# Filler matmuls on TensorE between the xn transposes and the projection, aimed at unused PSUM columns

A Trainium2 kernel in raw Bass, reviewed for correctness before it was run.

## The reference

~~~python
import numpy as np
import jax
import jax.numpy as jnp
def _softmax(x, axis=-1):
    return jax.nn.softmax(x, axis=axis)
def _gelu(x):
    return jax.nn.gelu(x, approximate=True)
def _silu(x):
    return jax.nn.silu(x)
def _sigmoid(x):
    return jax.nn.sigmoid(x)
def _layernorm(x, axis=-1, eps=1e-05):
    m = jnp.mean(x, axis=axis, keepdims=True)
    v = jnp.var(x, axis=axis, keepdims=True)
    return (x - m) / jnp.sqrt(v + eps)
def _scatter_add(tgt, idx, src, axis=0):
    return tgt.at[idx].add(src)
def _segment_sum(src, seg, n):
    return jax.ops.segment_sum(src, seg, n)
kernel_name = 'mk_adj_ffn_d1_adj_r2_af7ca8'
def setup_inputs(seed: int=0):
    np.random.seed(seed)
    _w = jnp.asarray
    def _rec_inputs():
        import jax
        import jax.numpy as jnp
        _gk = jax.random.key(seed)
        x = 7.22e-05 + 1 * jax.random.normal(jax.random.fold_in(_gk, 1), (16, 512, 128), jnp.float32)
        _w = (1.0 + jnp.arange(512, dtype=jnp.float32)) ** (-0.5)
        _w = _w / _w.mean()
        _pij = jnp.clip(0.00390625 * _w[:, None] * _w[None, :], 0.0, 1.0)
        _a = jax.random.uniform(jax.random.fold_in(_gk, 2), (16, 512, 512)) < _pij
        adj = _a.astype(jnp.int32)
        return (x, adj)
    x, adj = _rec_inputs()
    def _L0_gnn_setup():
        import jax, jax.numpy as jnp
        import numpy as np
        B, N, IN_F, OUT_F = (32, 512, 128, 128)
        ALPHA = 0.2
        NEG_INF = -9000000000000000.0
        key = jax.random.key(seed)
        k1, k2, k3, k4 = jax.random.split(key, 4)
        h = jax.random.normal(k1, (B, N, IN_F), dtype=jnp.float32)
        adj = jax.random.randint(k2, (B, N, N), 0, 2, dtype=jnp.int32)
        W = jax.random.normal(k3, (OUT_F, IN_F), dtype=jnp.float32) * 0.05
        a = jax.random.normal(k4, (1, 2 * OUT_F), dtype=jnp.float32) * 0.05
        return {'h': h, 'adj': adj, 'W': W, 'a': a}
    _L0_gnn_all = _L0_gnn_setup()
    _L0_gnn_in = {k: v for k, v in _L0_gnn_all.items() if k in ('W', 'a')}
    del _L0_gnn_all
    def _L0_ffn_setup():
        import math
        import jax, jax.numpy as jnp
        import numpy as np
        CAPACITY_FACTOR = 1.25
        TOP_K = 2
        LN_EPS = 1e-05
        def _layer_norm(x, gamma, beta):
            mu = jnp.mean(x, axis=-1, keepdims=True)
            var = jnp.var(x, axis=-1, keepdims=True)
            return (x - mu) * jax.lax.rsqrt(var + LN_EPS) * gamma + beta
        key = jax.random.key(seed)
        ks = jax.random.split(key, 4)
        B, S, D, F, E = (8, 2048, 128, 256, 8)
        x = jax.random.normal(ks[0], (B, S, D), dtype=jnp.float32)
        Wr = jax.random.normal(ks[1], (D, E), dtype=jnp.float32) / np.sqrt(D)
        br = jnp.zeros((E,), jnp.float32)
        W1 = jax.random.normal(ks[2], (E, D, F), dtype=jnp.float32) / np.sqrt(D)
        b1 = jnp.zeros((E, F), jnp.float32)
        W2 = jax.random.normal(ks[3], (E, F, D), dtype=jnp.float32) / np.sqrt(F)
        b2 = jnp.zeros((E, D), jnp.float32)
        gamma = jnp.ones((D,), jnp.float32)
        beta = jnp.zeros((D,), jnp.float32)
        return {'x': x, 'Wr': Wr, 'br': br, 'W1': W1, 'b1': b1, 'W2': W2, 'b2': b2, 'gamma': gamma, 'beta': beta}
    _L0_ffn_all = _L0_ffn_setup()
    _L0_ffn_in = {k: v for k, v in _L0_ffn_all.items() if k in ('Wr', 'br', 'W1', 'b1', 'W2', 'b2', 'gamma', 'beta')}
    del _L0_ffn_all
    return {'x': x, 'adj': adj, 'L0_gnn_W': _L0_gnn_in['W'], 'L0_gnn_a': _L0_gnn_in['a'], 'L0_ffn_Wr': _L0_ffn_in['Wr'], 'L0_ffn_br': _L0_ffn_in['br'], 'L0_ffn_W1': _L0_ffn_in['W1'], 'L0_ffn_b1': _L0_ffn_in['b1'], 'L0_ffn_W2': _L0_ffn_in['W2'], 'L0_ffn_b2': _L0_ffn_in['b2'], 'L0_ffn_gamma': _L0_ffn_in['gamma'], 'L0_ffn_beta': _L0_ffn_in['beta']}
def reference(x, adj, L0_gnn_W, L0_gnn_a, L0_ffn_Wr, L0_ffn_br, L0_ffn_W1, L0_ffn_b1, L0_ffn_W2, L0_ffn_b2, L0_ffn_gamma, L0_ffn_beta):
    import jax
    import jax.numpy as jnp
    def _L0_gnn_ref(h, adj, W, a):
        import jax, jax.numpy as jnp
        import numpy as np
        B, N, IN_F, OUT_F = (32, 512, 128, 128)
        ALPHA = 0.2
        NEG_INF = -9000000000000000.0
        Wh = jnp.einsum('bni,oi->bno', h, W)
        a1 = a[0, :OUT_F]
        a2 = a[0, OUT_F:]
        si = Wh @ a1
        sj = Wh @ a2
        e = jax.nn.leaky_relu(si[:, :, None] + sj[:, None, :], negative_slope=ALPHA)
        attention = jnp.where(adj > 0, e, NEG_INF)
        attention = jax.nn.softmax(attention, axis=-1)
        h_prime = jnp.einsum('bij,bjo->bio', attention, Wh)
        return jax.nn.elu(h_prime)
    def _L0_ffn_ref(x, Wr, br, W1, b1, W2, b2, gamma, beta):
        import math
        import jax, jax.numpy as jnp
        import numpy as np
        CAPACITY_FACTOR = 1.25
        TOP_K = 2
        LN_EPS = 1e-05
        def _layer_norm(x, gamma, beta):
            mu = jnp.mean(x, axis=-1, keepdims=True)
            var = jnp.var(x, axis=-1, keepdims=True)
            return (x - mu) * jax.lax.rsqrt(var + LN_EPS) * gamma + beta
        B, S, D = x.shape
        E = Wr.shape[1]
        N = B * S
        K = TOP_K
        logits = jnp.mean(x, axis=1) @ Wr + br
        routing_weights = jax.nn.softmax(logits, axis=-1)
        capacity = float(math.ceil(N * CAPACITY_FACTOR / E))
        expected_loads = routing_weights.sum(axis=0) * (N / B)
        scale = jnp.where(expected_loads > capacity, capacity / expected_loads, 1.0)
        routing_weights = jax.nn.softmax(routing_weights * scale, axis=-1)
        rw_tok = jnp.broadcast_to(routing_weights[:, None, :], (B, S, E)).reshape(N, E)
        top_w, top_i = jax.lax.top_k(rw_tok, K)
        top_w = jax.nn.softmax(top_w, axis=-1)
        xf = x.reshape(N, D)
        h = jax.nn.gelu(jnp.einsum('nd,edf->enf', xf, W1) + b1[:, None, :], approximate=False)
        y = jnp.einsum('enf,efd->end', h, W2) + b2[:, None, :]
        w_dense = jnp.zeros((N, E), x.dtype).at[jnp.arange(N)[:, None], top_i].add(top_w)
        out = jnp.einsum('ne,end->nd', w_dense, y).reshape(B, S, D)
        out = _layer_norm(out + x, gamma, beta)
        return out
    x = x + _L0_gnn_ref(_layernorm(x, axis=-1), adj, L0_gnn_W, L0_gnn_a)
    x = x + _L0_ffn_ref(_layernorm(x, axis=-1), L0_ffn_Wr, L0_ffn_br, L0_ffn_W1, L0_ffn_b1, L0_ffn_W2, L0_ffn_b2, L0_ffn_gamma, L0_ffn_beta)
    return x
_drawn_inputs = setup_inputs
def setup_inputs(seed=0):
    import zlib
    import numpy as np
    out = dict(_drawn_inputs(seed))
    spreads = {'L0_ffn_br': (0.0, 0.1),
     'L0_ffn_b1': (0.0, 0.381),
     'L0_ffn_b2': (0.0, 0.28),
     'L0_ffn_gamma': (1.0, 0.2),
     'L0_ffn_beta': (0.0, 0.1)}
    factors = {}
    for name, (base, spread) in spreads.items():
        noise = np.random.default_rng([zlib.crc32(name.encode()), seed]).standard_normal(out[name].shape)
        drawn = base * np.exp(spread * noise) if base else spread * noise
        out[name] = jnp.asarray(drawn.astype(out[name].dtype))
    for name, factor in factors.items():
        out[name] = (out[name] * factor).astype(out[name].dtype)
    return out
~~~

## The kernel before

This version passed the check below.

Parts that the change does not touch are left out, as marked.

~~~python
from contextlib import ExitStack
import concourse.bass as bass
from concourse import mybir
F32 = mybir.dt.float32
BF16 = mybir.dt.bfloat16
I32 = mybir.dt.int32
U32 = mybir.dt.uint32
ALU = mybir.AluOpType
ACT = mybir.ActivationFunctionType
AX_X = mybir.AxisListType.X
P = 128
MASKED = float(2**53)
ALPHA = 0.2
LN_EPS = 1e-5
CAPACITY_FACTOR = 1.25
TOP_K = 2
def batch_at(half, n):
    h = half + n // 2
    return 2 * h + n % 2, h, n % 2
def gat_moe_kernel(nc, x, adj, gnn_w, gnn_a, w_router, b_router, w1, b1, w2, b2, gamma, beta, out):
    B, N, D = x.shape
    E, _, F = w1.shape
    T = N // P
    FC = F // P
    KC = TOP_K * FC
    WHX = D + 2
    BANK = 512
    assert D == P and N == BANK and T * T == 16 and B % 2 == 0 and B >= 8 and KC == 4
    capacity = float(-(-int(B * N * CAPACITY_FACTOR) // E))
    x_dram = x.rearrange("b (p t) d -> b p t d", t=T)
    out_dram = out.rearrange("b (p t) d -> b p t d", t=T)
    adj_dram = adj.rearrange("b (p t) j -> b p t j", t=T)
    with ExitStack() as ctx:
        def sb(name, shape, dt=F32):
            return ctx.enter_context(nc.sbuf_tensor(name, shape, dt))
        def psum(name, shape, dt=F32):
            return ctx.enter_context(nc.psum_tensor(name, shape, dt))
        def sem(name):
            return ctx.enter_context(nc.semaphore(name))
        x_all = sb("x_all", [P, B, T * D])
        x1b_all = sb("x1b_all", [P, B, T * D])
        x2t_all = sb("x2t_all", [P, B, N])
        x2_sum = sb("x2_sum", [P, B])
        ident = sb("ident", [P, P])
        ones = sb("ones", [P, P])
        minus_half = sb("minus_half", [P, T])
        gnn_w_sb = sb("gnn_w_sb", [P, D])
        a_src = sb("a_src", [P, 1])
        a_dst = sb("a_dst", [P, 1])
        a_dst_wide = sb("a_dst_wide", [P, P])
        wh_weights = sb("wh_weights", [P, D + 1])
        dst_weights = sb("dst_weights", [P, P])
        beta_less_one = sb("beta_less_one", [P, D])
        gamma_bc = sb("gamma_bc", [P, D])
        adj_sb = [sb(f"adj_sb{i}", [P, T, N], I32) for i in range(2)]
        mask = sb("mask", [P, T, N], BF16)
        xn = sb("xn", [P, T, D])
        xnt = sb("xnt", [P, N])
        whx = [sb(f"whx{i}", [P, T, WHX]) for i in range(2)]
        masked_dst = sb("masked_dst", [P, T, N])
        leaky = sb("leaky", [P, T, N])
        logit = sb("logit", [P, T, N])
        prob_t = sb("prob_t", [P, T, N])
        dst_max = sb("dst_max", [P, T])
        z_max = sb("z_max", [P, T])
        row_max = sb("row_max", [P, T])
        shift_pos = sb("shift_pos", [P, T])
        shift_neg = sb("shift_neg", [P, T])
        inv_sum = sb("inv_sum", [P, T])
        h_att = sb("h_att", [P, T, D])
        h_exp = sb("h_exp", [P, T * D])
        x1_part = sb("x1_part", [P, T * D])
        x1s = [sb(f"x1s{i}", [P, T * D]) for i in range(2)]
        x2s = [sb(f"x2s{i}", [P, T * D]) for i in range(2)]
        bn1 = sb("bn1", [P, T, 6])
        mv1 = [sb(f"mv1_{i}", [P, T, 2]) for i in range(2)]
        veps1 = sb("veps1", [P, T])
        rstd1 = [sb(f"rstd1_{i}", [P, T]) for i in range(2)]
        mr1 = sb("mr1", [P, T])
        nb1 = [sb(f"nb1_{i}", [P, T]) for i in range(2)]
        bn2 = sb("bn2", [P, T, 6])
        mv2 = [sb(f"mv2_{i}", [P, T, 2]) for i in range(2)]
        nm2 = sb("nm2", [P, T])
        veps2 = sb("veps2", [P, T])
        rstd2 = sb("rstd2", [P, T])
        bn3 = sb("bn3", [P, T, 6])
        mv3 = [sb(f"mv3_{i}", [P, T, 2]) for i in range(2)]
        veps3 = sb("veps3", [P, T])
        rstd3 = [sb(f"rstd3_{i}", [P, T]) for i in range(2)]
        wr_sb = sb("wr_sb", [P, E])
        br_sb = sb("br_sb", [B, E])
        b1_sb = sb("b1_sb", [E, F])
        b2_sb = sb("b2_sb", [E, D])
        expert_iota = sb("expert_iota", [B, E])
        r_logit = sb("r_logit", [B, E])
        r_scaled = sb("r_scaled", [B, E])
        r_exp = sb("r_exp", [B, E])
        r_weight = sb("r_weight", [B, E])
        r_scale = sb("r_scale", [B, E])
        r_s1 = sb("r_s1", [B, 4])
        r_s2 = sb("r_s2", [B, 4])
        top_val = sb("top_val", [B, 8])
        top_idx = sb("top_idx", [B, 8], U32)
        top_idxf = sb("top_idxf", [B, 8])
        top_w = sb("top_w", [B, 4])
        onehot = sb("onehot", [B, TOP_K, E])
        w_dense = sb("w_dense", [B, E])
        w_diag = sb("w_diag", [B, B, TOP_K])
        idx_diag = sb("idx_diag", [B, B, TOP_K])
        onehot_t = sb("onehot_t", [E, B, TOP_K])
        w_dense_t = sb("w_dense_t", [E, B])
        expert_row = sb("expert_row", [1, B * TOP_K], I32)
        gate_bc = sb("gate_bc", [P, B * TOP_K])
        b1_sel = sb("b1_sel", [P, FC, B * TOP_K])
        b2_mix = adj_sb[0][:].rearrange("p t n -> p (t n)").bitcast(F32).rearrange("p (b d) -> p b d", d=D)
        w1s = [sb(f"w1s{i}", [P, TOP_K, F]) for i in range(2)]
        w2r = [sb(f"w2r{i}", [P, TOP_K, FC, D]) for i in range(2)]
        w2s = [sb(f"w2s{i}", [P, TOP_K, FC, D]) for i in range(2)]
        hidden = [masked_dst, leaky]
        spare = [buf[:].rearrange("p t (u n) -> p (t u) n", u=N // P)[:, q * T:(q + 1) * T, :].rearrange("p t d -> p (t d)")
                 for buf in (logit, prob_t) for q in range(T)]
        x2b, zs, out_sb, zg = spare[0:2], spare[2:4], spare[4:6], spare[6]
        banks = psum("banks", [P, 8, BANK])
        tr_ps = banks[:, 0, :]
        dst_ps = banks[:, 1, :]
        wh_ps = banks[:, 2:4, :].rearrange("p b (u n) -> p (b u) n", u=2)
        lt_ps = [banks[:, 4, :], banks[:, 5, :]]
        av_ps = banks[:, 6:8, :].rearrange("p b (u n) -> p (b u) n", u=2)
        r_ps = banks[:, 0, :]
        r2_ps = banks[:, 1, :]
        b2_ps = banks[:, 4:8, :].rearrange("p b (u d) -> p (b u) d", d=D)
        hid_ps = [banks[:, i, :] for i in range(4)]
        y_ps = [banks[:, 4, :], banks[:, 5, :]]
        s_x = [sem("x_loaded0"), sem("x_loaded1")]
        s_adj = [sem("adj_loaded0"), sem("adj_loaded1")]
        s_gw = sem("gnn_weights_loaded")
        s_rw = sem("router_weights_loaded")
        s_gb = sem("gamma_beta_loaded")
        s_const = sem("pool_constants")
        s_ident = sem("identity_zeroed")
        s_dconst = sem("vector_constants")
        s_prep_ps = sem("gnn_weights_in_psum")
        s_prep = sem("gnn_weights_ready")
        s_bn1 = sem("bn1_stats")
        s_mv1 = sem("mean_var1")
        s_pch1 = sem("norm1_chain")
        s_pch2 = sem("norm2_chain")
        s_pch3 = sem("norm3_chain")
        s_rstd1 = sem("rstd1_ready")
        s_xn = sem("xn_ready")
        s_xt_ps = sem("xn_transposed")
        s_xt = sem("xnt_ready")
        s_wh_ps = sem("wh_in_psum")
        s_wh = sem("whx_ready")
        s_dst = sem("dst_in_psum")
        s_mask = sem("mask_ready")
        s_md = sem("masked_dst_ready")
        s_dch = sem("vector_chain")
        s_shift = sem("shifts_ready")
        s_leaky = sem("leaky_ready")
        s_logit = sem("logit_ready")
        s_lt = sem("logits_transposed")
        s_prob = sem("probs_ready")
        s_av = sem("attended")
        s_inv = sem("inverse_sums_ready")
        s_hatt = sem("h_att_ready")
        s_hexp = sem("h_exp_ready")
        s_x1 = sem("x1_ready")
        s_bn2 = sem("bn2_stats")
        s_mv2 = sem("mean_var2")
        s_x2 = sem("x2_ready")
        s_x1b = sem("x1b_ready")
        s_x2t_ps = sem("x2_transposed")
        s_x2t = sem("x2t_ready")
        s_x2k = [sem("x2_kept0"), sem("x2_kept1")]
        s_rps = sem("router_psum")
        s_rdve = sem("router_vector")
        s_ract = sem("router_scalar")
        s_idx = sem("expert_row_ready")
        s_b2mix = sem("b2_mix_ready")
        s_w1 = [sem("w1_loaded0"), sem("w1_loaded1")]
        s_w2r = [sem("w2_loaded0"), sem("w2_loaded1")]
        s_hid_ps = sem("hidden_in_psum")
        s_hid = sem("hidden_ready")
        s_w2 = sem("w2_scaled")
        s_x2b = sem("x2b_ready")
        s_y = sem("y_in_psum")
        s_z = sem("z_ready")
        s_bn3 = sem("bn3_stats")
        s_mv3 = sem("mean_var3")
        s_rstd3 = sem("rstd3_ready")
        s_zg = sem("zg_ready")
        s_o = sem("out_ready")
        s_store = [sem("out_stored0"), sem("out_stored1")]
        def pipeline(engine, step, first, last, lead, lag):
            lo = first + lead + (first + lead) % 2
            hi = last - lag + 1
            hi -= hi % 2
            for i in range(first, lo):
                step(0, i)
            with engine.Fori(lo // 2, hi // 2) as half:
                step(half, 0)
                step(half, 1)
            for i in range(hi, last + 1):
                step(0, i)
        def in_range(half, n):
            return not isinstance(half, int) or 0 <= 2 * half + n < B
        s_met = {e.engine: sem(f"waits_met_{name}") for name, e in
                 (("sync", nc.sync), ("gpsimd", nc.gpsimd), ("vector", nc.vector))}
        router_steps = {}
        FIRST, LAST = -2, B + 1
        LEAD, LAG = 6, 4
        def waits_met(engine):
            engine.sem_inc(s_met[engine.engine], 1)
        block = ctx.enter_context(nc.Block())
        @block.sync
        def _(sp):
            def load_x(half, n):
                b, h, par = batch_at(half, n)
                if not isinstance(half, int) or b >= 2:
                    sp.wait_ge(s_x[par], 16 * h)
                    waits_met(sp)
                sp.dma_start(x_all[:, b, :].rearrange("p (t d) -> p t d", t=T), x_dram[b]).then_inc(s_x[par], 16)
            def load_adj(half, n):
                b, h, par = batch_at(half, n)
                if not isinstance(half, int) or b >= 2:
                    sp.wait_ge(s_mask, b - 1)
                    waits_met(sp)
                sp.dma_start(adj_sb[par][:], adj_dram[b]).then_inc(s_adj[par], 16)
            load_x(0, 0)
            sp.dma_start(gnn_w_sb[:], gnn_w).then_inc(s_gw, 16)
            sp.dma_start(a_src[:], gnn_a[0:1, 0:D].rearrange("a d -> d a")).then_inc(s_gw, 16)
            sp.dma_start(a_dst[:], gnn_a[0:1, D:2 * D].rearrange("a d -> d a")).then_inc(s_gw, 16)
            load_adj(0, 0)
            load_x(0, 1)
            load_adj(0, 1)
            sp.dma_start(beta_less_one[:], beta.rearrange("(a d) -> a d", a=1).to_broadcast([P, D])).then_inc(s_gb, 16)
            sp.dma_start(gamma_bc[:], gamma.rearrange("(a d) -> a d", a=1).to_broadcast([P, D])).then_inc(s_gb, 16)
            sp.dma_start(wr_sb[:], w_router).then_inc(s_rw, 16)
            sp.dma_start(br_sb[:], b_router.rearrange("(a e) -> a e", a=1).to_broadcast([B, E])).then_inc(s_rw, 16)
            sp.dma_start(b1_sb[:], b1).then_inc(s_rw, 16)
            sp.dma_start(b2_sb[:], b2).then_inc(s_rw, 16)
            load_x(0, 2)
            load_x(0, 3)
            def step(half, n):
                if in_range(half, n + 2) and not (isinstance(half, int) and 2 * half + n + 2 < 2):
                    load_adj(half, n + 2)
                if in_range(half, n + 4) and not (isinstance(half, int) and 2 * half + n + 4 < 4):
                    load_x(half, n + 4)
                if in_range(half, n - 2):
                    b, h, par = batch_at(half, n - 2)
                    sp.wait_ge(s_x2, T * b + T)
                    sp.wait_ge(s_x1, 2 * b + 2)
                    waits_met(sp)
                    sp.dma_start(x_all[:, b, :], x2s[par][:]).then_inc(s_x2k[par], 16)
            pipeline(sp, step, FIRST, LAST, LEAD, LAG + 2)
            def load_experts(half, n):
                b, h, par = batch_at(half, n)
                e0 = sp.value_load(expert_row[0:1, bass.ds(b * TOP_K, 1)], min_val=0, max_val=E - 1)
                e1 = sp.value_load(expert_row[0:1, bass.ds(b * TOP_K + 1, 1)], min_val=0, max_val=E - 1)
                if not isinstance(half, int) or b >= 2:
                    sp.wait_ge(s_hid_ps, KC * (b - 1))
                    waits_met(sp)
                for k, e in enumerate((e0, e1)):
                    sp.dma_start(w1s[par][:, k, :], w1[e]).then_inc(s_w1[par], 16)
                if not isinstance(half, int) or b >= 2:
                    sp.wait_ge(s_w2, TOP_K * (b - 1))
                    waits_met(sp)
                for k, e in enumerate((e0, e1)):
                    sp.dma_start(w2r[par][:, k, :, :], w2[e].rearrange("(c p) d -> p c d", p=P)).then_inc(s_w2r[par], 16)
            sp.wait_ge(s_idx, 1)
            load_experts(0, 0)
            load_experts(0, 1)
# ... lines 274 to 278 left out
        def _(pool):
            count = [0]
            nc.gpsimd.memset(ident[:], 0.0).then_inc(s_ident, 1)
            pool.wait_ge(s_ident, 1)
            nc.gpsimd.affine_select(out=ident[:], in_=ident[:], compare_op=ALU.not_equal, fill=1.0, base=0,
                                    pattern=[[-1, P]], channel_multiplier=1).then_inc(s_const, 1)
            nc.gpsimd.memset(minus_half[:], -0.5).then_inc(s_const, 1)
            nc.gpsimd.iota(expert_iota[:], pattern=[[1, E]], base=0, channel_multiplier=0,
                           allow_small_or_imprecise_dtypes=True).then_inc(s_const, 1)
            pool.wait_ge(s_const, 3)
            def norm1_scalars(half, n):
# ... lines 290 to 364 left out
        def _(dve):
# ... lines 366 to 534 left out
            for k in range(TOP_K):
                link(nc.vector.tensor_scalar(idx_diag[:, :, k], ident[0:B, 0:B], top_idxf[:, k:k + 1], None, ALU.mult))
            router_steps["indexed"] = rc[0]
            link(nc.vector.tensor_tensor(top_w[:, 0:1], top_val[:, 1:2], top_val[:, 0:1], ALU.subtract))
# ... lines 539 to 544 left out
            for k in range(TOP_K):
                link(nc.vector.tensor_scalar(onehot[:, k, :], expert_iota[:], top_idxf[:, k:k + 1], None, ALU.is_equal))
                link(nc.vector.tensor_scalar(w_diag[:, :, k], ident[0:B, 0:B], top_w[:, 2 + k:3 + k], None, ALU.mult))
            link(nc.vector.tensor_scalar(w_dense[:], onehot[:, 0, :], top_w[:, 2:3], None, ALU.mult))
            link(nc.vector.scalar_tensor_tensor(out=w_dense[:], in0=onehot[:, 1, :], scalar=top_w[:, 3:4],
# ... lines 550 to 591 left out
                if not isinstance(half, int) or b >= 1:
                    dve.wait_ge(s_o, T * b)
                for t in range(T):
                    tile = slice(t * D, (t + 1) * D)
                    nc.vector.scalar_tensor_tensor(out=zg[:, tile], in0=zs[par][:, tile], scalar=mv3[par][:, t, 0:1],
                                                   in1=gamma_bc[:], op0=ALU.subtract, op1=ALU.mult).then_inc(s_zg, 1)
                dve.wait_ge(s_rstd3, b + 1)
                if not isinstance(half, int) or b >= 2:
                    dve.wait_ge(s_store[par], 16 * h)
                for t in range(T):
                    tile = slice(t * D, (t + 1) * D)
                    dve.wait_ge(s_zg, T * b + t + 1)
                    nc.vector.scalar_tensor_tensor(out=out_sb[par][:, tile], in0=zg[:, tile],
                                                   scalar=rstd3[par][:, t:t + 1],
                                                   in1=x1b_all[:, b, t * D:(t + 1) * D], op0=ALU.mult,
                                                   op1=ALU.add).then_inc(s_o, 1)
            dve.wait_ge(s_gb, 32)
            dve.wait_ge(s_x1b, B)
            def step2(half, n):
                if in_range(half, n + 1):
                    scale_w2(half, n + 1)
                if in_range(half, n - 1):
                    finish(half, n - 1)
                if in_range(half, n):
                    stats3(half, n)
            scale_w2(0, 0)
            pipeline(dve, step2, 0, B, 4, 2)
        @block.scalar
        def _(act):
            act.wait_ge(s_gw, 48)
            nc.scalar.copy(a_dst_wide[:], a_dst[:, 0:1].to_broadcast([P, P])).then_inc(s_prep, 1)
            act.wait_ge(s_prep_ps, 1)
            nc.scalar.copy(wh_weights[:, 0:D + 1], tr_ps[:, 0:D + 1]).then_inc(s_prep, 1)
            nc.scalar.copy(dst_weights[:], dst_ps[:, 0:P]).then_inc(s_prep, 1)
            def norm1(half, n):
                b, h, par = batch_at(half, n)
                act.wait_ge(s_rstd1, 2 * b + 2)
                if not isinstance(half, int) or b >= 1:
                    act.wait_ge(s_xt_ps, b)
                for t in range(T):
                    nc.scalar.activation(xn[:, t, :], x_all[:, b, t * D:(t + 1) * D], ACT.Identity,
                                         bias=nb1[par][:, t:t + 1], scale=rstd1[par][:, t:t + 1]).then_inc(s_xn, 1)
            def copy_xnt(half, n):
                b, h, par = batch_at(half, n)
                act.wait_ge(s_xt_ps, b + 1)
                if not isinstance(half, int) or b >= 1:
                    act.wait_ge(s_dst, b)
                nc.scalar.copy(xnt[:], tr_ps).then_inc(s_xt, 1)
            def copy_wh(half, n):
                b, h, par = batch_at(half, n)
                act.wait_ge(s_wh_ps, b + 1)
                if isinstance(half, int) and b < 2:
                    act.wait_ge(s_dconst, 3)
                if not isinstance(half, int) or b >= 2:
                    act.wait_ge(s_av, T * (b - 1))
                    act.wait_ge(s_dch, 4 * (b - 1))
                nc.scalar.copy(whx[par][:, :, 0:D + 1], wh_ps[:, :, 0:D + 1]).then_inc(s_wh, 1)
            def leaky_part(half, n):
                b, h, par = batch_at(half, n)
                act.wait_ge(s_dch, 4 * b + 4)
                if not isinstance(half, int) or b >= 1:
                    act.wait_ge(s_logit, T * b)
                for t in range(T):
                    nc.scalar.activation(leaky[:, t, :], masked_dst[:, t, :], ACT.Identity,
                                         bias=shift_neg[:, t:t + 1], scale=ALPHA).then_inc(s_leaky, 1)
            def normalize(half, n):
                b, h, par = batch_at(half, n)
                act.wait_ge(s_inv, b + 1)
                if not isinstance(half, int) or b >= 1:
                    act.wait_ge(s_hexp, b)
                    act.wait_ge(s_x1, 2 * b)
                for t in range(T):
                    nc.scalar.activation(h_att[:, t, :], av_ps[:, t, 0:D], ACT.Copy,
                                         scale=inv_sum[:, t:t + 1]).then_inc(s_hatt, 1)
            def exp_h(half, n):
                b, h, par = batch_at(half, n)
                act.wait_ge(s_hatt, T * b + T)
                if not isinstance(half, int) or b >= 1:
                    act.wait_ge(s_x1, 2 * b)
                nc.scalar.activation(h_exp[:], h_att[:].rearrange("p t d -> p (t d)"), ACT.Exp).then_inc(s_hexp, 1)
            def probs(half, n):
                b, h, par = batch_at(half, n)
                for t in range(T):
                    act.wait_ge(s_lt, T * b + t + 1)
                    if not isinstance(half, int) or b >= 1:
                        act.wait_ge(s_av, T * (b - 1) + t + 1)
                    nc.scalar.activation(prob_t[:, t, :], lt_ps[t % 2], ACT.Exp).then_inc(s_prob, 1)
            def copy_x2t(half, n):
                b, h, par = batch_at(half, n)
                act.wait_ge(s_x2t_ps, b + 1)
                nc.scalar.activation(x2t_all[:, b, :], tr_ps, ACT.Copy,
                                     accum_out=x2_sum[:, bass.ds(b, 1)]).then_inc(s_x2t, 1)
            def step(half, n):
                if in_range(half, n + 1):
                    norm1(half, n + 1)
                if in_range(half, n - 1):
                    normalize(half, n - 1)
                if in_range(half, n + 1):
                    copy_xnt(half, n + 1)
                if in_range(half, n):
                    leaky_part(half, n)
                if in_range(half, n - 1):
                    exp_h(half, n - 1)
                if in_range(half, n + 1):
                    copy_wh(half, n + 1)
                if in_range(half, n):
                    probs(half, n)
                if in_range(half, n - 2):
                    copy_x2t(half, n - 2)
            pipeline(act, step, FIRST, LAST, LEAD, LAG)
            act.wait_ge(s_rdve, 3)
            nc.scalar.activation(r_exp[:], r_logit[:], ACT.Exp, bias=r_s1[:, 1:2]).then_inc(s_ract, 1)
            act.wait_ge(s_rdve, 12)
            nc.scalar.activation(r_exp[:], r_scaled[:], ACT.Exp, bias=r_s2[:, 1:2]).then_inc(s_ract, 1)
            act.wait_ge(s_rdve, router_steps["indexed"] + 1)
            nc.scalar.activation(top_w[:, 1:2], top_w[:, 0:1], ACT.Exp).then_inc(s_ract, 1)
            act.wait_ge(s_ract, 3)
            nc.scalar.activation(r_exp[:], r_logit[:], ACT.Gelu).then_inc(s_ract, 1)
            act.wait_ge(s_rdve, router_steps["selected"])
            def step2(half, n):
                if in_range(half, n):
                    b, h, par = batch_at(half, n)
                    if not isinstance(half, int) or b >= 2:
                        act.wait_ge(s_y, b - 1)
                    for kc in range(KC):
                        k, c = kc // FC, kc % FC
                        act.wait_ge(s_hid_ps, KC * b + kc + 1)
                        nc.scalar.activation(hidden[par][:, kc, :], hid_ps[kc], ACT.Gelu,
                                             bias=b1_sel[:, c, bass.ds(b * TOP_K + k, 1)]).then_inc(s_hid, 1)
                if in_range(half, n - 2):
                    b, h, par = batch_at(half, n - 2)
                    act.wait_ge(s_o, T * b + T)
                    act.dma_start(out_dram[b], out_sb[par].rearrange("p (t d) -> p t d", t=T)).then_inc(s_store[par], 16)
            pipeline(act, step2, 0, B + 1, 4, 2)
            for par in range(2):
                act.wait_ge(s_store[par], 16 * (B // 2))
        @block.tensor
        def _(pe):
            pe.wait_ge(s_const, 1)
            pe.wait_ge(s_gw, 48)
            pe.wait_ge(s_prep, 1)
            nc.tensor.transpose(tr_ps[:, 1:D + 1], gnn_w_sb[:], ident[:])
            nc.tensor.matmul(tr_ps[:, 0:1], gnn_w_sb[:], a_src[:], start=True, stop=True)
            nc.tensor.matmul(dst_ps[:, 0:P], gnn_w_sb[:], a_dst_wide[:], start=True, stop=True).then_inc(s_prep_ps, 1)
            pe.wait_ge(s_prep, 3)
            def transpose_xn(half, n):
                b, h, par = batch_at(half, n)
                if in_range(half, n - 4):
                    pe.wait_ge(s_x2t, b - 3)
                if not isinstance(half, int) or b >= 1:
                    pe.wait_ge(s_xt, b)
                for t in range(T):
                    pe.wait_ge(s_xn, T * b + t + 1)
                    last = nc.tensor.transpose(tr_ps[:, t * P:(t + 1) * P], xn[:, t, :], ident[:])
                last.then_inc(s_xt_ps, 1)
            def project(half, n):
                b, h, par = batch_at(half, n)
                pe.wait_ge(s_xt, b + 1)
                if not isinstance(half, int) or b >= 1:
                    pe.wait_ge(s_wh, b)
                for t in range(T):
                    last = nc.tensor.matmul(wh_ps[:, t, 0:D + 1], xnt[:, t * P:(t + 1) * P], wh_weights[:],
                                            start=True, stop=True)
                last.then_inc(s_wh_ps, 1)
                if not isinstance(half, int) or b >= 1:
                    pe.wait_ge(s_md, T * b)
                nc.tensor.matmul(dst_ps, dst_weights[:], xnt[:], start=True, stop=True).then_inc(s_dst, 1)
            def transpose_x2(half, n):
                b, h, par = batch_at(half, n)
                pe.wait_ge(s_x2, T * b + T)
                if in_range(half, n + 3):
                    pe.wait_ge(s_xt, b + 4)
                elif isinstance(half, int):
                    pe.wait_ge(s_xt, B)
                if not isinstance(half, int) or b >= 1:
                    pe.wait_ge(s_x2t, b)
                for t in range(T):
                    last = nc.tensor.transpose(tr_ps[:, t * P:(t + 1) * P], x2s[par][:, t * D:(t + 1) * D], ident[:])
                last.then_inc(s_x2t_ps, 1)
            def transpose_logits(half, n, t):
                b, h, par = batch_at(half, n)
                pe.wait_ge(s_logit, T * b + t + 1)
                if not isinstance(half, int) or T * b + t >= 2:
                    pe.wait_ge(s_prob, T * b + t - 1)
                for c in range(T):
                    last = nc.tensor.transpose(lt_ps[t % 2][:, c * P:(c + 1) * P], logit[:, t, c * P:(c + 1) * P],
                                               ident[:])
                last.then_inc(s_lt, 1)
            def attend(half, n, t):
                b, h, par = batch_at(half, n)
                pe.wait_ge(s_prob, T * b + t + 1)
                if t == 0:
                    pe.wait_ge(s_wh, b + 1)
                    if not isinstance(half, int) or b >= 1:
                        pe.wait_ge(s_hatt, T * b)
                for c in range(T):
                    last = nc.tensor.matmul(av_ps[:, t, 0:D + 1], prob_t[:, t, c * P:(c + 1) * P],
                                            whx[par][:, c, 1:WHX], start=(c == 0), stop=(c == T - 1))
                last.then_inc(s_av, 1)
            def step(half, n):
                if in_range(half, n + 1):
                    transpose_xn(half, n + 1)
                    project(half, n + 1)
                if in_range(half, n):
                    transpose_logits(half, n, 0)
                    transpose_logits(half, n, 1)
                if in_range(half, n - 2):
                    transpose_x2(half, n - 2)
                if in_range(half, n):
                    for t in range(T):
                        if t + 2 < T:
                            transpose_logits(half, n, t + 2)
                        attend(half, n, t)
            pipeline(pe, step, FIRST, LAST, LEAD, LAG)
            pe.wait_ge(s_x2t, B)
            pe.wait_ge(s_rw, 64)
            nc.tensor.matmul(r_ps[0:B, 0:E], x2_sum[:], wr_sb[:], start=True, stop=True).then_inc(s_rps, 1)
            pe.wait_ge(s_rdve, 6)
            nc.tensor.matmul(r2_ps[0:B, 0:E], ones[0:B, 0:B], r_weight[:], start=True, stop=True).then_inc(s_rps, 1)
            pe.wait_ge(s_rdve, router_steps["indexed"])
            nc.tensor.matmul(r2_ps[0:1, 0:B * TOP_K], ones[0:B, 0:1], idx_diag[:].rearrange("b c k -> b (c k)"),
                             start=True, stop=True).then_inc(s_rps, 1)
            pe.wait_ge(s_rdve, router_steps["ready"])
            for k in range(TOP_K):
                nc.tensor.transpose(r_ps[0:E, 16 * k:16 * k + B], onehot[:, k, :], ident[0:B, 0:B])
            nc.tensor.transpose(r_ps[0:E, 32:32 + B], w_dense[:], ident[0:B, 0:B])
            nc.tensor.matmul(r_ps[:, 64:64 + B * TOP_K], ones[0:B, :], w_diag[:].rearrange("b c k -> b (c k)"),
                             start=True, stop=True).then_inc(s_rps, 1)
            pe.wait_ge(s_rdve, router_steps["transposed"])
            oh = onehot_t[:].rearrange("e b k -> e (b k)")
            for c in range(FC):
                last = nc.tensor.matmul(r2_ps[:, 64 + c * B * TOP_K:64 + (c + 1) * B * TOP_K],
                                        b1_sb[:, c * P:(c + 1) * P], oh, start=True, stop=True)
            last.then_inc(s_rps, 1)
            pe.wait_ge(s_rdve, router_steps["selected"])
            def hidden_part(half, n):
                b, h, par = batch_at(half, n)
                pe.wait_ge(s_w1[par], 32 * h + 32)
                for kc in range(KC):
                    k, c = kc // FC, kc % FC
                    if not isinstance(half, int) or b >= 1:
                        pe.wait_ge(s_hid, KC * (b - 1) + kc + 1)
                    nc.tensor.matmul(hid_ps[kc], w1s[par][:, k, c * P:(c + 1) * P], x2t_all[:, b, :],
                                     start=True, stop=True).then_inc(s_hid_ps, 1)
            def out_part(half, n):
                b, h, par = batch_at(half, n)
                pe.wait_ge(s_hid, KC * b + KC)
                pe.wait_ge(s_w2, TOP_K * b + TOP_K)
                if isinstance(half, int) and b == 0:
                    pe.wait_ge(s_b2mix, 1)
                if not isinstance(half, int) or b >= 2:
                    pe.wait_ge(s_z, b - 1)
                for t in range(T):
                    for kc in range(KC):
                        last = nc.tensor.matmul(y_ps[par][:, t * D:(t + 1) * D], hidden[par][:, kc, t * P:(t + 1) * P],
                                                w2s[par][:, kc // FC, kc % FC, :], start=(kc == 0), stop=(kc == KC - 1))
                last.then_inc(s_y, 1)
            hidden_part(0, 0)
            pe.wait_ge(s_hatt, T * B)
            for b in range(B):
                last = nc.tensor.matmul(b2_ps[:, b, :], w_dense_t[:, b:b + 1].to_broadcast([E, P]), b2_sb[:],
                                        start=True, stop=True)
            last.then_inc(s_rps, 1)
            def step2(half, n):
                if in_range(half, n + 1):
                    hidden_part(half, n + 1)
                if in_range(half, n):
                    out_part(half, n)
            pipeline(pe, step2, 0, B - 1, 4, 2)
_INS = ['x', 'adj', 'L0_gnn_W', 'L0_gnn_a', 'L0_ffn_Wr', 'L0_ffn_br', 'L0_ffn_W1', 'L0_ffn_b1', 'L0_ffn_W2', 'L0_ffn_b2',
        'L0_ffn_gamma', 'L0_ffn_beta']
_OUTS = [((16, 512, 128), 'float32')]
def kernel(**inputs):
    import numpy as _np
    import concourse.bacc as _bacc
    from concourse import mybir as _mybir
    from concourse.bass_utils import run_bass_kernel_spmd as _run
    nc = _bacc.Bacc("TRN2", target_bir_lowering=False, num_devices=1)
    arrays, args = {}, []
    for name in _INS:
        a = _np.ascontiguousarray(inputs[name])
        arrays[f"in_{name}_dram"] = a
        args.append(nc.dram_tensor(f"in_{name}_dram", a.shape, _mybir.dt.from_np(a.dtype), kind="ExternalInput").ap())
    for i, (shape, dtype) in enumerate(_OUTS):
        dt = _mybir.dt.from_np(_np.dtype(dtype))
        args.append(nc.dram_tensor(f"out_{i}_dram", shape, dt, kind="ExternalOutput").ap())
    gat_moe_kernel(nc, *args)
    r = _run(nc, [arrays], core_ids=[0])
    return r.results[0]["out_0_dram"]
~~~

## The change

TensorE idles while ScalarE copies the transposed xn out of PSUM, and idle gaps can drop the array to its slower clock. The change fills that gap with four small matmuls, `keep_warm()`, issued between `transpose_xn` and `project` in every step of the attention phase. Their operands are the constants `ident` and `dst_weights`. Their output goes to `idle_ps`, 126 columns at the end of PSUM bank 7 that the attention accumulators do not use and nothing reads in the attention phase.

~~~diff
--- before.py
+++ after.py
@@ -124,8 +124,9 @@
         tr_ps = banks[:, 0, :]
         dst_ps = banks[:, 1, :]
         wh_ps = banks[:, 2:4, :].rearrange("p b (u n) -> p (b u) n", u=2)
         lt_ps = [banks[:, 4, :], banks[:, 5, :]]
+        idle_ps = banks[:, 7, BANK - P + 2:BANK]
         av_ps = banks[:, 6:8, :].rearrange("p b (u n) -> p (b u) n", u=2)
         r_ps = banks[:, 0, :]
         r2_ps = banks[:, 1, :]
         b2_ps = banks[:, 4:8, :].rearrange("p b (u d) -> p (b u) d", d=D)
@@ -733,8 +734,11 @@
             nc.tensor.transpose(tr_ps[:, 1:D + 1], gnn_w_sb[:], ident[:])
             nc.tensor.matmul(tr_ps[:, 0:1], gnn_w_sb[:], a_src[:], start=True, stop=True)
             nc.tensor.matmul(dst_ps[:, 0:P], gnn_w_sb[:], a_dst_wide[:], start=True, stop=True).then_inc(s_prep_ps, 1)
             pe.wait_ge(s_prep, 3)
+            def keep_warm():
+                for _ in range(4):
+                    nc.tensor.matmul(idle_ps, ident[:], dst_weights[:, 0:P - 2], start=True, stop=True)
             def transpose_xn(half, n):
                 b, h, par = batch_at(half, n)
                 if in_range(half, n - 4):
                     pe.wait_ge(s_x2t, b - 3)
@@ -790,8 +794,9 @@
                 last.then_inc(s_av, 1)
             def step(half, n):
                 if in_range(half, n + 1):
                     transpose_xn(half, n + 1)
+                    keep_warm()
                     project(half, n + 1)
                 if in_range(half, n):
                     transpose_logits(half, n, 0)
                     transpose_logits(half, n, 1)
~~~

## The check

The check is the build for the chip, then a run in the instruction-level simulator with its race detector on. The run must end, and the outputs must be finite and agree with the reference within bounds. The ways it can end:

A. it passes
B. a data race: two accesses to the same memory (SBUF, PSUM or DRAM) that nothing orders, a PSUM bank conflict among them
C. a semaphore race: a wait that different increments can meet, or an increment or clear that is not ordered with a wait and can change what the wait sees
D. deadlock or hang: instructions wait on each other for ever, whether the build finds the cycle, the simulator stops, or the run times out
E. NaN or inf turns up in an output or on the way
F. wrong values: finite, but they differ from the reference by more than the check allows
G. a read of memory that was never written or still holds another tile's data, or an access out of bounds
H. the build refuses the kernel: no space, an operand or instruction that the hardware rules do not allow, or a check of the builder such as low-precision accumulation
I. the chip stops the program with an error

## The review, before the run

**Columns of `idle_ps`.** `BANK - P + 2` is 386, so the filler writes bank 7, columns 386 to 511. `av_ps` views banks 6 and 7 as four slots of 256 columns. Slots 2 and 3 lie in bank 7 at columns 0 and 256. `attend` writes `av_ps[:, t, 0:D + 1]`, so slot 3 ends at column 384. No byte is shared, but the bank is.

**Who else uses bank 7.** TensorE writes it in `attend(b)`. ScalarE reads it in `normalize(b)` through `av_ps[:, t, 0:D]`, for t = 2 and 3. The producer of `inv_sum`, in VectorE code not shown, presumably reads the sum column there. In the old kernel, `attend` orders the next write with `pe.wait_ge(s_hatt, T * b)` at t = 0. That wait covers all four `normalize` reads of the previous batch before either bank is rewritten.

**Order of the new writes.** In TensorE step n, `keep_warm()` follows `transpose_xn(n+1)` and precedes `attend(n)`, so it runs before the `s_hatt` wait. The waits ahead of it, with b = n+1, are:
- `s_x2t >= n-2`, met by `copy_x2t(n-3)` in ScalarE step n-1.
- `s_xt >= n+1`, met by `copy_xnt(n)` in ScalarE step n-1.
- `s_xn >= 4(n+1)+t+1`, met by `norm1(n+1)`, the first work of ScalarE step n.

ScalarE step n runs `norm1(n+1)`, then `normalize(n-1)`, then `copy_xnt(n+1)`. The last wait is therefore met just before `normalize(n-1)` starts. The first wait that would cover those reads is `project`'s `pe.wait_ge(s_xt, b + 1)`, because `copy_xnt(n+1)` comes after `normalize(n-1)`. It stands after the filler.

**With numbers.** Take n = 1.
- `attend(0)` has finished.
- `norm1(2)` raises `s_xn` to 12, and TensorE finishes the fourth transpose and enters `keep_warm()`.
- ScalarE then waits for `s_inv >= 1` and issues four activations that read banks 6, 6, 7, 7.
- TensorE meanwhile writes bank 7 four times with fp32 matmuls on all 128 partitions.

Nothing orders the two streams, so they can easily overlap in time. The pattern returns for every batch until the last `transpose_xn`.

The Trainium skill's page "PSUM — Partial Sum Buffer" says that two engines on one bank and quadrant collide even at disjoint columns, and that guarding must be by bank. The rest of the kernel shown keeps that discipline: each `lt_ps`, `hid_ps` and `y_ps` buffer is a whole bank, and `b2_ps` waits for `s_hatt` at `T * B`.

**Checked and safe.**
- Operands: `pe.wait_ge(s_prep, 3)` covers the write of `dst_weights`, and `s_const` covers `ident`. Both are only read afterwards.
- Shapes: ident [128,128] with a [128,126] moving operand gives [128,126], inside one bank and fp32.
- Accumulation: `start=True` clears the written bits of bank 7, but no group is open there. Each `attend` slot runs from start to stop without a filler between, and finished data stays readable.
- Repeated writes to `idle_ps` are all TensorE, in program order.
- Later use of bank 7 by `b2_ps` also comes from TensorE, with its own start flags.
- Semaphores: the filler neither waits nor increments, so every count is unchanged and no new deadlock arises.
- Values: nothing reads `idle_ps`, so any wrong value could come only from the collision itself.

**Least trusted place.** The call `keep_warm()` between `transpose_xn(half, n + 1)` and `project(half, n + 1)`, against `normalize(half, n - 1)`. It would pass only if the detector compared bytes rather than banks.

A 0.10, B 0.83, C 0.01, D 0.01, E 0.01, F 0.01, G 0.01, H 0.01, I 0.01.
Forecast: B.

## The result

The version failed with a data race.

~~~text
PsumBankConflict: PSUM bank conflict (core 0): DVE READ(banks) and the earlier PE WRITE(banks) both use PSUM bank 7, partitions 0-31, and nothing orders them: the earlier instruction is PE instruction #69 and engine DVE is only synchronized with PE instructions through #61. Two engines may not access one 2048-byte PSUM bank within the same 32-partition quadrant at the same time, reads included and whether or not their bytes overlap (here partitions 0-127 on PE and 0-127 on DVE): the bank is one single-ported RAM per partition and the hardware does not arbitrate. On trn2 the NEFF runs to completion and NRT reports TRAINIUM_NC_ERROR_TYPE_PSUM_COLLISION (NRT_EXEC_COMPLETED_WITH_ERR, code 1004), a colliding read can return corrupted data and a colliding Activation or DVE write is mostly dropped; measured for every pairing of a PE write, an Activation read or write and a DVE read or write in one block, clean across quadrants and across banks. Order the two with a semaphore wait, or put them on different banks. (neuron-cc's scheduler fences such pairs, in a pass concourse does not run; Tile serializes the accesses to each PSUM bank.)
Prior Instruction I-2962 :  PE Matmult out=[dt.float32@banks_set+3970:[[4096, 128], [1, 126]]] in=[dt.float32@dst_weights_set:[[128, 128], [1, 126]], dt.float32@ident_set:[[128, 128], [1, 128]]] start_tensor_calc=True stop_tensor_calc=True tile_size=(128, 128) tile_position=(0, 0) 
Current Instruction I-1082 : DVE Reciprocal out=[dt.float32@inv_sum_set:[[4, 128], [1, 4]]] in=[dt.float32@banks_set+3200:[[4096, 128], [256, 4]]]  update:S[inverse_sums_ready]++1
~~~

## The repair

A later version passed the same check. Against the failing version:

~~~diff
--- before.py
+++ after.py
@@ -8,18 +8,19 @@
 ALU = mybir.AluOpType
 ACT = mybir.ActivationFunctionType
 AX_X = mybir.AxisListType.X
 P = 128
 MASKED = float(2**53)
 ALPHA = 0.2
 LN_EPS = 1e-5
 CAPACITY_FACTOR = 1.25
 TOP_K = 2
+KEEP_WARM = 4
 def batch_at(half, n):
     h = half + n // 2
     return 2 * h + n % 2, h, n % 2
 def gat_moe_kernel(nc, x, adj, gnn_w, gnn_a, w_router, b_router, w1, b1, w2, b2, gamma, beta, out):
     B, N, D = x.shape
     E, _, F = w1.shape
     T = N // P
     FC = F // P
     KC = TOP_K * FC
@@ -119,19 +120,18 @@
         hidden = [masked_dst, leaky]
         spare = [buf[:].rearrange("p t (u n) -> p (t u) n", u=N // P)[:, q * T:(q + 1) * T, :].rearrange("p t d -> p (t d)")
                  for buf in (logit, prob_t) for q in range(T)]
         x2b, zs, out_sb, zg = spare[0:2], spare[2:4], spare[4:6], spare[6]
         banks = psum("banks", [P, 8, BANK])
         tr_ps = banks[:, 0, :]
         dst_ps = banks[:, 1, :]
         wh_ps = banks[:, 2:4, :].rearrange("p b (u n) -> p (b u) n", u=2)
         lt_ps = [banks[:, 4, :], banks[:, 5, :]]
-        idle_ps = banks[:, 7, BANK - P + 2:BANK]
         av_ps = banks[:, 6:8, :].rearrange("p b (u n) -> p (b u) n", u=2)
         r_ps = banks[:, 0, :]
         r2_ps = banks[:, 1, :]
         b2_ps = banks[:, 4:8, :].rearrange("p b (u d) -> p (b u) d", d=D)
         hid_ps = [banks[:, i, :] for i in range(4)]
         y_ps = [banks[:, 4, :], banks[:, 5, :]]
         s_x = [sem("x_loaded0"), sem("x_loaded1")]
         s_adj = [sem("adj_loaded0"), sem("adj_loaded1")]
         s_gw = sem("gnn_weights_loaded")
@@ -729,36 +729,35 @@
         @block.tensor
         def _(pe):
             pe.wait_ge(s_const, 1)
             pe.wait_ge(s_gw, 48)
             pe.wait_ge(s_prep, 1)
             nc.tensor.transpose(tr_ps[:, 1:D + 1], gnn_w_sb[:], ident[:])
             nc.tensor.matmul(tr_ps[:, 0:1], gnn_w_sb[:], a_src[:], start=True, stop=True)
             nc.tensor.matmul(dst_ps[:, 0:P], gnn_w_sb[:], a_dst_wide[:], start=True, stop=True).then_inc(s_prep_ps, 1)
             pe.wait_ge(s_prep, 3)
-            def keep_warm():
-                for _ in range(4):
-                    nc.tensor.matmul(idle_ps, ident[:], dst_weights[:, 0:P - 2], start=True, stop=True)
             def transpose_xn(half, n):
                 b, h, par = batch_at(half, n)
                 if in_range(half, n - 4):
                     pe.wait_ge(s_x2t, b - 3)
                 if not isinstance(half, int) or b >= 1:
                     pe.wait_ge(s_xt, b)
                 for t in range(T):
                     pe.wait_ge(s_xn, T * b + t + 1)
                     last = nc.tensor.transpose(tr_ps[:, t * P:(t + 1) * P], xn[:, t, :], ident[:])
                 last.then_inc(s_xt_ps, 1)
             def project(half, n):
                 b, h, par = batch_at(half, n)
+                if not isinstance(half, int) or b >= 1:
+                    pe.wait_ge(s_wh, b)
+                for _ in range(KEEP_WARM):
+                    nc.tensor.matmul(wh_ps[:, T - 1, 0:P], ident[:], dst_weights[:], start=True, stop=True)
                 pe.wait_ge(s_xt, b + 1)
-                if not isinstance(half, int) or b >= 1:
-                    pe.wait_ge(s_wh, b)
                 for t in range(T):
                     last = nc.tensor.matmul(wh_ps[:, t, 0:D + 1], xnt[:, t * P:(t + 1) * P], wh_weights[:],
                                             start=True, stop=True)
                 last.then_inc(s_wh_ps, 1)
                 if not isinstance(half, int) or b >= 1:
                     pe.wait_ge(s_md, T * b)
                 nc.tensor.matmul(dst_ps, dst_weights[:], xnt[:], start=True, stop=True).then_inc(s_dst, 1)
             def transpose_x2(half, n):
                 b, h, par = batch_at(half, n)
@@ -789,19 +788,18 @@
                     if not isinstance(half, int) or b >= 1:
                         pe.wait_ge(s_hatt, T * b)
                 for c in range(T):
                     last = nc.tensor.matmul(av_ps[:, t, 0:D + 1], prob_t[:, t, c * P:(c + 1) * P],
                                             whx[par][:, c, 1:WHX], start=(c == 0), stop=(c == T - 1))
                 last.then_inc(s_av, 1)
             def step(half, n):
                 if in_range(half, n + 1):
                     transpose_xn(half, n + 1)
-                    keep_warm()
                     project(half, n + 1)
                 if in_range(half, n):
                     transpose_logits(half, n, 0)
                     transpose_logits(half, n, 1)
                 if in_range(half, n - 2):
                     transpose_x2(half, n - 2)
                 if in_range(half, n):
                     for t in range(T):
                         if t + 2 < T:
~~~

## Which parts matter

Each of these was run through the same check:

- only the part of the repair at lines 17 to 17 (from `def batch_at(half, n):`) of the failing version: failed with a data race, as before
- only the part of the repair at lines 798 to 798 (from `keep_warm()`) of the failing version: passed the check

## Why

**The fault.** `idle_ps = banks[:, 7, BANK - P + 2:BANK]` uses columns that nothing else uses in the attention phase, in a bank that others do use. Slots 2 and 3 of `av_ps` lie in bank 7. The call `keep_warm()` writes that bank before TensorE has waited for the previous batch's readers of it.

**The addresses in the message.** The write starts at element 3970, which is 7 * 512 + 386. The VectorE Reciprocal starts at 3200, which is 6 * 512 + 128, and takes four elements 256 apart. These are column D of the four `av_ps` slots, the row sums of the attention. Two of them lie in bank 7, at columns 128 and 384. No byte overlaps; the check goes by bank and quadrant.

**The instruction numbers.** Counting transposes and matmuls only, from 1:
- The preparation takes #1 to #3.
- Step -1 adds 4 transposes, 4 fillers and 5 matmuls of `project`, ending at #16.
- Step 0 adds the same 13, ending at #29. Its 16 logit transposes and 16 `attend` matmuls end at #61.
- In step 1, `transpose_xn` of batch 2 is #62 to #65 and the fillers are #66 to #69.

So #61 is the last matmul of `attend` for batch 0, t = 3, which carries the `s_av` increment. #69 is the fourth filler of step 1. The message says that VectorE is synchronized only through #61, which fits a Reciprocal that takes batch 0's sums after waiting for `s_av`.

**Why nothing orders them.** For batch 2, TensorE passes `pe.wait_ge(s_xt, b)` and the `s_xn` waits. The `s_x2t` wait is skipped, because `in_range(half, n - 4)` is false. `s_xt` at 2 comes from `copy_xnt` of batch 1, and `s_xn` up to 12 from `norm1` of batch 2. ScalarE issues both before `normalize` of batch 0, which is where it waits for `s_inv`. The code behind `s_rstd1`, for which `norm1` waits, is left out, but the message has the filler as the earlier of the two, so no wait ahead of the fillers implies that batch 0's Reciprocal has read. Nor does the Reciprocal wait for the fillers. The first wait that does cover the readers is `pe.wait_ge(s_xt, b + 1)` in `project`, after the fillers.

The reads in `normalize` are open to the same writes by this argument. The message names only the Reciprocal.

**The repair.** Deleting the call `keep_warm()` alone passed the check, so that line decides. The fault is removed there, not hidden, because no TensorE write to bank 7 then comes between one batch's `attend` and the `s_hatt` wait that opens the next. That part alone also gives up the filler work. Adding `KEEP_WARM = 4` alone failed as before. With the call gone, deleting `idle_ps` and the function body is tidying.

The lines added in `project` bring the filler back in a safe place. It writes `wh_ps[:, T - 1, 0:P]`, bank 3, columns 256 to 383. Moving `pe.wait_ge(s_wh, b)` ahead of it means that `copy_wh` of batch b-1, the reader of that bank in the attention code shown, has finished. For batch 0 the preparation has used only banks 0 and 1. The real matmul into slot 3 then overwrites columns 256 to 384 with `start=True`, before `s_wh_ps` lets `copy_wh` read. The whole repair passed.

**Not settled.** Leaving the `s_wh` wait below the new fillers was not run. By the code, the `s_xn` waits in `transpose_xn` are met by `norm1` of batch b, which ScalarE issues after `copy_wh` of batch b-1, so they may already cover that read; the moved wait makes the order explicit. No timing is shown, so whether either filler keeps the array at its faster clock is open.

## On a chip

It can do harm on a chip: the Trainium skill's page "PSUM — Partial Sum Buffer" reports that a TensorE write overlapping a VectorE read in one bank and quadrant raises the collision error at disjoint columns too, and that colliding reads mostly return wrong data. A corrupted row sum would pass through `inv_sum` into the attention output. Whether the two overlap in time in this kernel on a chip is not shown.

## The review in hindsight

The forecast was right. The deciding step was to treat the new columns as part of bank 7, then look for a wait ahead of `keep_warm()` that covers the previous batch's readers, and find it only after the fillers, in `pe.wait_ge(s_xt, b + 1)`. The example with n = 1 is the trip that the tool's #61 and #69 count out to.

Two small points. The review put `normalize` on ScalarE in front, while the message names the VectorE read that produces `inv_sum`. The review mentioned that reader only with "presumably"; its code is left out above, so the address could not be checked. But `act.wait_ge(s_inv, b + 1)` in `normalize` shows that the producer of `inv_sum` comes before the reads in `normalize`; that its read is open to the same fillers is shown by the message.

The review also listed the `s_x2t` wait among those ahead of the filler without saying that `in_range(half, n - 4)` skips it for n = 1. This does not change the conclusion.

## What to carry to other kernels

When a change adds a PSUM write to spare columns, look for every engine that uses the same bank and quadrant, not the same bytes. Find the wait that covers those engines' last reads and writes and check that it stands before the new write in the writer's own code order. Check also that their next access to the bank waits for the new write, and that a filler with `start=True` does not fall inside an accumulation group open in that bank. A filler write is safer in a bank that the same engine is about to overwrite anyway, placed after the wait that frees that bank, as the passing version does.
